# A change to a kernel

A Trainium2 kernel in raw Bass. Each change is traced through the code before it is run; then its result is given, and at the end why.

## The inputs

From the reference program:

~~~python
kernel_name = 'mk_conv_seq_d2_conv_nchw192_r2_380ab9'
~~~

The reference program's inputs, by name, type and shape:

~~~text
x: float32 [8, 96, 32, 32]
L0_conv_W_in: float32 [96, 384]
L0_conv_conv_w: float32 [192, 1, 4]
L0_conv_conv_b: float32 [192]
L0_conv_W_x: float32 [192, 38]
L0_conv_W_dt: float32 [6, 192]
L0_conv_b_dt: float32 [192]
L0_conv_A_log: float32 [192, 16]
L0_conv_D: float32 [192]
L0_conv_W_out: float32 [192, 96]
L0_conv_ln_g: float32 [96]
L0_conv_ln_b: float32 [96]
L1_conv_ln_g: float32 [96]
L1_conv_ln_b: float32 [96]
L1_conv_W_in: float32 [96, 384]
L1_conv_conv_w: float32 [192, 4]
L1_conv_conv_b: float32 [192]
L1_conv_W_xproj: float32 [192, 38]
L1_conv_W_dt: float32 [6, 192]
L1_conv_b_dt: float32 [192]
L1_conv_A_log: float32 [192, 16]
L1_conv_D: float32 [192]
L1_conv_W_out: float32 [192, 96]
~~~

## The kernel

This version passes the check below. Parts that the changes do not touch are left out, as marked.

~~~python
import itertools
import numpy as np
import concourse.bass as bass
from concourse import mybir
from contextlib import ExitStack
B, C, H, W = 8, 96, 32, 32
T = H * W
DI = 2 * C
NS = 16
RANK = C // 16
TAPS = 4
P = 128
DM = DI - P
PAIRS = B // 2
HALF = T // 2
BIG = 1.0e34
EPS = 1e-5
ROWS, FWD, BWD = "rows", "fwd", "bwd"
LAYER = {ROWS: 0, FWD: 1, BWD: 1}
TILES = 3
B_ROWS = 2 * NS
SPLIT_ROWS = B_ROWS + 2 * RANK
C_AT = 64
X_ROWS = C_AT + 2 * NS
DT_TERMS = ((0, 0), (0, 1), (1, 0), (1, 1), (0, 2), (2, 0))
# ... lines 26 to 32 stand in the diff
B_LEAD = 6
BY_POOL = {ROWS: (2, 8, 13, 17, 19, 23, 26, 30, 31, 37, 47),
           FWD: (3, 7, 9, 11, 13, 15, 16, 17, 20, 25, 27, 31, 42),
# ... lines 36 to 46 stand in the diff
for _layer in range(2):
    _cols["w_xr", _layer] = (_at, DI)
    _at += DI
    _cols["taps", _layer] = (_at, TAPS * DI)
    _at += TAPS * DI
for _layer in range(2):
# ... lines 53 to 66 stand in the diff
    for u in range(6):
        out.append((at["xr"][u], "xr_first", u))
        out.append((at["xr"][u] + 1, "xr", u))
        out.append((at["xr"][u] + 2, "silu", u))
# ... lines 71 to 85 stand in the diff
            out.append((at["z"][u] + 1, "gate", u))
    return [(s, name, kind, pair, i) for s, name, i in sorted(out, key=lambda x: x[0])]
def fills_post(kind, pair, at=None):
    t = at or POST[kind]
    out = [(t["gated"][k], "gated", k) for k in range(TILES)]
    out += [(t["w_out"][c], "w_out", c) for c in range(4)]
    if kind == ROWS:
        out += [(t["centre"][c], "centre", c) for c in range(4)]
        out += [(t["var"][c], "var", c) for c in range(8)]
        out += [(t["log"][i], "log", i) for i in range(4)]
        out += [(t["rstd"][i], "rstd", i) for i in range(4)]
        out += [(t["norm"][i], "norm", i) for i in range(4)]
# ... lines 98 to 120 stand in the diff
    def item(kind, pair, *fills):
        slots = [[] for _ in range(STEPS)]
        for f in fills:
            for s, *job in f:
                slots[s].append(tuple(job))
        return {"kind": kind, "pair": pair, "slots": slots}
    def alone(*fills):
# ... lines 128 to 165 stand in the diff
        part["step"] = step
        if part["kind"]:
            step += STEPS
        for slot in part["slots"]:
# ... lines 170 to 176 left out
def build_program(nc, x, wpack, out):
    f32, bf16 = mybir.dt.float32, mybir.dt.bfloat16
    ALU, ACT = mybir.AluOpType, mybir.ActivationFunctionType
    PARTS = plan()
    ITEMS = [p for p in PARTS if p["kind"]]
    ALL_STEPS = STEPS * len(ITEMS)
    with ExitStack() as ctx:
        sb = lambda name, shape, dt=f32: ctx.enter_context(nc.sbuf_tensor(name, shape, dt))
# ... lines 185 to 192 stand in the diff
        w_conv = sb("w_conv", [C, 2, TAPS, DI])
# ... lines 194 to 206 stand in the diff
        b_centre = sb("b_centre", [C, 1])
        w_sum = sb("w_sum", [P, 2])
        ring = sb("ring", [P, RING, T])
        c_ring = sb("c_ring", [P, C_RING, T])
# ... lines 211 to 217 stand in the diff
        b_rows = nc.dram_tensor("b_rows", (2, 2, NS, T), f32, kind="Internal").ap()
        c_rows = nc.dram_tensor("c_rows", (2, 2, NS, T), f32, kind="Internal").ap()
# ... lines 220 to 231 stand in the diff
            return ROWS if pair == PAIRS - 1 else FWD
        yv_of = lambda kind, pair, k: yv[y_name(kind, pair)][:, k, :]
        sz_of = lambda kind, pair, k: sz[y_name(kind, pair)][:, k, :]
# ... lines 235 to 245 stand in the diff
        produced = [sem(f"bank_produced_{i}") for i in range(2)]
        evacuated = [sem(f"bank_evacuated_{i}") for i in range(2)]
        K = {n: {k: sem(f"{n}_{k}") for k in LAYER} for n in (
            "skip_done", "hi_done", "mid_ready", "c_cut", "hi_ready", "bc_loaded", "dt_loaded",
            "dt_exp", "dt_logged", "dt_added", "set_ready")}
        u_done = sem("u_done_rows")
        th_ready = sem("tanh_ready")
        gated_done = {k: sem(f"gated_done_{k}") for k in (ROWS, BWD)}
        x_loaded = [sem(f"x_loaded_{i}") for i in range(2)]
        out_stored, logged, rstd_done, norm_done = sem("out_stored"), sem("logged"), sem("rstd_done"), sem("norm_done")
        affine_done, s_split, s_sums = sem("affine_done"), sem("w_dt_split"), sem("w_sums")
        unit_of = {j[:4]: j[4] for p in PARTS for slot in p["slots"] for j in slot}
        by_pool = [g % STEPS in BY_POOL[ITEMS[g // STEPS]["kind"]] for g in range(ALL_STEPS)]
        pool_steps = [g for g in range(ALL_STEPS) if by_pool[g]]
# ... lines 260 to 274 stand in the diff
        made = {"silu": "xr", "gate": "z"}
        takes = lambda name: "xr_first" if name in ("xr", "silu") else "z" if name == "gate" else name
        def unit_for(name, kind, pair, i):
            return unit_of[takes(name), kind, pair, i]
        def landed(eng, name, kind, pair, *which):
            last = {}
            for i in which:
                u = unit_for(name, kind, pair, i)
# ... lines 283 to 294 stand in the diff
        def step_at(g):
            it = ITEMS[g // STEPS]
            s = g % STEPS
            return it["kind"], it["pair"], s // NS, s % NS
        def walk(order, job, LEAD=LEAD, **phases):
            for n, part in enumerate(PARTS):
                if not part["kind"]:
                    for j in part["slots"][0]:
                        job(*j)
                    continue
                g0 = part["step"]
                if n and not PARTS[n - 1]["kind"]:
                    for phase in order:
                        if phase in LEAD:
                            for g in range(LEAD[phase]):
                                phases[phase](g0 + g)
                for s in range(STEPS):
                    for phase in order:
                        if phase == "jobs":
                            for j in part["slots"][s]:
                                job(*j)
                        elif phase in LEAD:
                            if s + LEAD[phase] < STEPS or PARTS[n + 1]["kind"]:
                                phases[phase](g0 + s + LEAD[phase])
                        else:
                            phases[phase](g0 + s)
        @block.sync
        def _(sp):
# ... lines 323 to 329 left out
            sp.dma_start(ring[0:DT_ROWS, 0:2, 0:3 * P],
                         wpack[0:DT_ROWS, _cols["w_dt", 0][0]:].rearrange("p (l c) -> p l c", l=2)).then_inc(s_w, 16)
            def job(name, kind, pair, i, unit, use):
                if name == "load":
                    dst = source(kind, pair)
                    if pair > 1:
                        if pair > 2:
                            landed(sp, "z", ROWS, pair - 1, 4, 5)
                        wait(sp, out_stored, 64 * (pair - 2))
# ... lines 339 to 399 stand in the diff
                kind, pair, k, n = step_at(g)
                if g % STEPS == 0:
                    pe.wait_ge(K["bc_loaded"][kind], BC_LOADS * (pair + 1))
                if by_pool[g]:
# ... lines 404 to 428 stand in the diff
                room(unit)
                for n, (w, m) in enumerate(terms):
                    last = nc.tensor.matmul(bank[0:rows, unit % 2, :], w, m, start=(n == 0), stop=(n == len(terms) - 1))
                last.then_inc(produced[unit % 2], 1)
            def convolve(unit, kind, pair, k, j, shifts):
                layer, src = LAYER[kind], source(kind, pair)
                if k < 2:
                    parts = [(0, P, k * 0, k)]
                else:
                    parts = [(b * DM, DM, P, b) for b in range(2)]
# ... lines 439 to 457 left out
            def job(name, kind, pair, i, unit, use):
# ... lines 459 to 486 left out
                    nc.tensor.matmul(bank[0:C, unit % 2, 0:1], col("centre")[0:C, :], col("ln")[0:C, 1:2],
                                     start=True, stop=True).then_inc(produced[unit % 2], 1)
# ... lines 489 to 496 left out
                elif name == "w_out":
                    pe.wait_ge(gated_done[kind], 3 * (pair + 1))
                    w, own = col("w_out", layer), slice(k * DM, (k + 1) * DM)
                    product(unit, C, [(w[:, 0:C], half(yv_of(kind, pair, k), j)),
                                      (w[own, C:2 * C], half(yv_of(kind, pair, 2), j)[own, :])])
                elif name == "centre":
                    pe.wait_ge(norm_done, 4 * pair + k + 1)
                    product(unit, C, [(w_centre[:, :], half(x1[:, k, :], j))])
                elif name == "var":
# ... lines 506 to 512 stand in the diff
            for layer in range(2):
# ... lines 514 to 523 stand in the diff
                m = dve_before[g]
                if m >= A_RING:
                    act.wait_ge(h_ready, dve_steps[m - A_RING] + 1)
                decay(g, a_ring[:, a_slot(g), :], a_ready)
            def look_ahead_psum(g):
                if g >= ALL_STEPS or not by_pool[g]:
                    return
                wait(act, h_ready, g - 1)
# ... lines 532 to 540 left out
            def empty(unit, last):
                last.then_inc(evacuated[unit % 2], 1)
            def job(name, kind, pair, i, unit, use):
# ... lines 544 to 546 left out
                if name == "xr":
# ... lines 548 to 554 left out
                    nc.scalar.activation(src, src, ACT.Tanh, bias=bias).then_inc(th_ready, 1)
                elif name == "skip" and kind != BWD:
                    landed(act, "silu", kind, pair, 2 * i, 2 * i + 1)
                    nc.scalar.activation(yv_of(kind, pair, i), xs[:, i, :], ACT.Identity,
                                         scale=sm[:, m_of(i), 6:7]).then_inc(K["skip_done"][kind], 1)
                elif name == "z":
                    src = full(unit)
                    table("exp_and_others")
                    nc.scalar.activation(half(sz_of(kind, pair, k), j), src, ACT.Copy)
# ... lines 564 to 593 stand in the diff
                elif name == "w_out":
                    src = full(unit)[0:C, :]
                    if kind == ROWS:
# ... lines 597 to 600 left out
                elif name == "centre":
                    src = full(unit)[0:C, :]
# ... lines 603 to 623 left out
        def _(dve):
            dve.wait_ge(s_w, 80)
            nc.vector.memset(eps[:, :], EPS)
            for layer in range(2):
                w = small[layer][:, :, 0:5]
                last = nc.vector.tensor_scalar(w, w, 0.5, None, ALU.mult)
            last.then_inc(s_halved, 1)
            def fold(layer):
                w_l = w_conv[:, layer, :, :]
                x_l = a_ring[0:C, 0:1, layer * DI:(layer + 1) * DI].to_broadcast([C, TAPS, DI])
                nc.vector.scalar_tensor_tensor(out=w_l, in0=w_l, scalar=0.5, in1=x_l, op0=ALU.mult, op1=ALU.mult).then_inc(s_taps, 1)
            fold(0)
# ... lines 636 to 647 stand in the diff
                    part = w_dt[:, layer, :, :].rearrange("p k c -> p (k c)")
                    masks = col("split")[0:DT_ROWS, :]
                    nc.vector.tensor_copy(hi, f).then_inc(s_split, 1)
                    dve.wait_ge(s_split, 4 * layer + 1)
                    nc.vector.scalar_tensor_tensor(out=f, in0=hi, scalar=masks[:, 0:1], in1=f, op0=ALU.mult, op1=ALU.add).then_inc(s_split, 1)
                    dve.wait_ge(s_split, 4 * layer + 2)
                    nc.vector.tensor_copy(hi, f).then_inc(s_split, 1)
                    dve.wait_ge(s_split, 4 * layer + 3)
                    nc.vector.scalar_tensor_tensor(out=part, in0=hi, scalar=masks[:, 1:2], in1=f, op0=ALU.mult, op1=ALU.add).then_inc(s_split, 1)
# ... lines 657 to 664 left out
                nc.vector.tensor_scalar(w_centre[:, :], col("centre")[0:C, :], col("ln")[0:C, 0:1], None, ALU.mult)
                dve.wait_ge(s_sums, 3)
                dve.wait_ge(s_nega, 2)
# ... lines 668 to 670 left out
                last = nc.vector.tensor_scalar(neg_a[:, :, :], neg_a[:, :, :], -1.0, None, ALU.mult)
                last.then_inc(s_const, 1)
            def look_ahead(g):
                if g >= ALL_STEPS:
                    return
# ... lines 676 to 685 stand in the diff
                if j == 0:
                    dve.wait_ge(K["skip_done"][kind], 3 * pair + k + 1)
                    if kind == FWD:
# ... lines 689 to 699 stand in the diff
                h = ring[:, g % RING, :]
                if by_pool[g]:
                    dve.wait_ge(a_in_psum, pool_before[g] + 1)
                    dve.wait_ge(b_made, pool_before[g] + 1)
                    a, b = b_ps[:, g % 2, :], b_ring[:, b_slot(g), :]
                else:
# ... lines 706 to 712 stand in the diff
                                             op0=ALU.mult, op1=ALU.add).then_inc(h_ready, 1)
            def take_last(g):
# ... lines 715 to 717 left out
            def job(name, kind, pair, i, unit, use):
# ... lines 719 to 735 left out
                elif name == "skip" and kind == BWD:
                    dve.wait_ge(K["skip_done"][FWD], 3 * pair + i + 1)
                    landed(dve, "silu", kind, pair, 2 * i, 2 * i + 1)
                    y = yv_of(kind, pair, i)
                    nc.vector.scalar_tensor_tensor(out=y, in0=xs[:, i, :], scalar=sm[:, m_of(i), 6:7], in1=y,
                                                   op0=ALU.mult, op1=ALU.add).then_inc(K["skip_done"][kind], 1)
                elif name == "split_hi":
# ... lines 743 to 753 stand in the diff
        @block.gpsimd
        def _(pool):
# ... lines 756 to 774 stand in the diff
                    if kind != ROWS:
                        nc.gpsimd.tensor_tensor(u, d, xs[:, i, :], ALU.mult).then_inc(K["set_ready"][kind], 1)
                        return
                    nc.gpsimd.tensor_tensor(u, d, xs[:, i, :], ALU.mult).then_inc(u_done, 1)
                    pool.wait_ge(u_done, 3 * pair + nth(i))
                    starts = d.rearrange("p (s t) -> p s t", t=W)[:, :, 0:1]
                    nc.gpsimd.memset(starts, BIG).then_inc(K["set_ready"][kind], 1)
                elif name == "gated":
                    pool.wait_ge(y_taken, 2 * (tile_of(kind, pair) + i + 1))
# ... lines 784 to 793 left out
def pack(inputs):
    wp = np.zeros((P, NCOL), np.float32)
    def put(name, layer, a, row=0, at=0):
        c = _cols[name, layer][0] + at
        wp[row:row + a.shape[0], c:c + a.shape[1]] = a
    for layer, pre in enumerate(("L0_conv_", "L1_conv_")):
        g = lambda n: np.asarray(inputs[pre + n])
        w_in, w_x, w_dt, w_out = g("W_in"), g("W_x" if layer == 0 else "W_xproj"), g("W_dt"), g("W_out")
# ... lines 802 to 806 left out
        for b in range(2):
# ... lines 808 to 810 left out
            for q in range(len(DT_TERMS)):
                put("w_dt", layer, w_dt[:, :P], RANK * (2 * q + b), b * P)
                put("w_dt", layer, w_dt[:, P:], RANK * (2 * q + b), 2 * P + b * DM)
        put("w_out", layer, w_out[:P])
# ... lines 815 to 826 stand in the diff
        for g in range(3):
            for n in range(NS):
                sel[(g * 2 + b) * NS + n, b, n] = 1.0
    split = np.zeros((DT_ROWS, 2), np.float32)
    for q, (_, g) in enumerate(DT_TERMS):
# ... lines 832 to 847 left out
~~~

## The check

Each version is built for the chip and then run in the instruction-level simulator with its race detector on. The run must end, and the outputs must be finite and agree with the reference within bounds. A version can fail by a data race, a semaphore race, a deadlock, NaN or inf, wrong values, a read of memory that it has not written, or a refusal by the build. The simulator fills memory that was never written with NaN and refuses most reads of bytes that still belong to an earlier tile.

## Change 1, to the kernel above

~~~diff
--- before.py
+++ after.py
@@ -26,7 +26,7 @@
 DT_ROWS = 2 * RANK * len(DT_TERMS)
 STEPS = TILES * NS
 RING = 6
-C_RING = 4
+C_RING = 3
 C_LEAD = 3
 A_RING = 2
 B_RING = 2
@@ -36,11 +36,11 @@
            BWD: (5, 7, 10, 11, 15, 16, 19, 21, 23, 27, 31, 33, 41, 43)}
 _cols, _at = {}, 0
 for _name, _n in [("w_z", DI), ("w_dbl", 3 * X_ROWS), ("w_out", 2 * C),
-                  ("small", 2 * 7), ("a_log", 2 * NS)]:
+                  ("small", 2 * 7), ("a_log", 3 * NS // 2)]:
     for _layer in range(2):
         _cols[_name, _layer] = (_at, _n)
         _at += _n
-for _name, _n in [("ident", P), ("mean", C), ("centre", C), ("sel", 2 * NS), ("split", 2), ("ln", 4)]:
+for _name, _n in [("stack", DM), ("mean", C), ("centre", C), ("sel", 2 * NS), ("split", 2), ("ln", 4)]:
     _cols[_name, None] = (_at, _n)
     _at += _n
 NKEPT = _at
@@ -53,14 +53,15 @@
     _cols["w_dt", _layer] = (_at, 3 * P)
     _at += 3 * P
 NCOL = _at
-PE_ORDER = ("ahead", "sum_0", "jobs", "sum_1")
+PE_ORDER = ("ahead", "sum", "jobs")
 ACT_ORDER = ("ahead_a2", "ahead_a", "jobs")
 SP_ORDER = ("ahead_b", "ahead_c", "jobs")
 POOL_ORDER = ("ahead_b", "product", "jobs")
 DVE_ORDER = ("take_0", "scan", "take_1", "ahead", "jobs", "last")
 LEAD = {"ahead": 1, "ahead_c": C_LEAD, "ahead_a": 2, "ahead_a2": 1, "ahead_b": 3}
 SP_LEAD = dict(LEAD, ahead_b=B_LEAD)
-SUM_LAG = 4
+SUM_LAG = 3
+TAKE_AT = 4
 def fills_prep(kind, pair, at=None):
     at = at or PREP
     out = []
@@ -71,15 +72,15 @@
     for k in range(TILES):
         out.append((at["skip"][k], "skip", k))
     for j in range(2):
-        for n, name in enumerate(("dbl", "split_hi", "split_mid", "split_lo")):
+        for n, name in enumerate(("dbl", "split_hi", "split_mid", "split_lo", "bc_in")):
             out.append((at["dbl"][j] + n, name, j))
-    out.append((at["dbl"][1] + 4, "bc_in", 0))
     for u in range(6):
         out.append((at["dt"][u], "dt", u))
     for k in range(TILES):
         out.append((at["exp"][k], "dt_exp", k))
         out.append((at["ln"][k], "dt_ln", k))
         out.append((at["u"][k], "u", k))
+        out.append((at["two"][k], "two", k))
     if kind != BWD:
         for u in range(6):
             out.append((at["z"][u], "z", u))
@@ -98,23 +99,23 @@
         out += [(t["affine"][i], "affine", i) for i in range(2)]
     return [(s, name, kind, pair, i) for s, name, i in sorted(out, key=lambda x: x[0])]
 PREP = dict(xr=(0, 2, 4, 6, 8, 10), skip=(14, 16, 16), dbl=(13, 16),
-            dt=(22, 23, 34, 34, 27, 26), exp=(26, 38, 31), ln=(30, 39, 33), u=(31, 42, 34),
-            z=(18, 20, 22, 24, 25, 28))
-POST = {ROWS: dict(gated=(2, 2, 7), w_out=(12, 13, 15, 17), var=(19, 20, 20, 21, 33, 34, 35, 35),
-                   log=(30, 30, 38, 39), rstd=(31, 31, 42, 44), norm=(31, 31, 43, 44), centre=(33, 33, 33, 34),
-                   affine=(44, 46)),
-        BWD: dict(gated=(0, 2, 4), w_out=(11, 12, 13, 14))}
-LATER = {"skip": (0, 1, 2), "dt": {4: 1, 5: 2, 2: 6, 3: 7},
-         "dt_exp": {2: 3, 1: 9}, "dt_ln": {2: 3, 1: 9}, "u": {2: 4, 1: 10}}
-LATER_Z = (8, 9, 10, 24, 30, 32)
-SECOND_ROWS = dict(xr=(12, 14, 16, 18, 20, 22), skip=(26, 28, 30),
-                   dbl=(25, 28), dt=(34, 35, 38, 39, 36, 37), exp=(36, 40, 38), ln=(37, 42, 39),
-                   u=(38, 43, 39), z=(36, 37, 39, 40, 41, 43))
-FAST_POST = dict(gated=(1, 2, 4), w_out=(6, 7, 9, 9), var=(7, 9, 9, 9, 17, 18, 20, 21), log=(9, 11, 20, 21),
-                 rstd=(11, 13, 22, 22), norm=(11, 13, 22, 24), centre=(14, 14, 16, 16), affine=(23, 26))
-FIRST_IMAGE = dict(xr=(28, 29, 31, 32, 34, 35), skip=(42, 43, 45),
-                   dbl=(38, 41), dt=(47, 48, 50, 52, 48, 49), exp=(49, 52, 51), ln=(51, 56, 51),
-                   u=(61, 63, 62), z=(1, 3, 5, 7, 9, 11))
+            dt=(22, 23, 34, 35, 50, 51), exp=(24, 36, 52), ln=(25, 37, 53), u=(26, 39, 55), two=(32, 48, 64),
+            z=(18, 20, 25, 26, 28, 30))
+POST = {ROWS: dict(gated=(2, 2, 8), w_out=(12, 13, 15, 17), var=(19, 20, 20, 21, 36, 37, 37, 38),
+                   log=(30, 30, 40, 40), rstd=(31, 31, 43, 44), norm=(31, 31, 43, 44), centre=(33, 33, 34, 34),
+                   affine=(45, 46)),
+        BWD: dict(gated=(0, 2, 8), w_out=(11, 12, 13, 14))}
+FIRST = dict(xr=(0, 1, 2, 3, 4, 5), skip=(48, 49, 50), dbl=(12, 13),
+             dt=(22, 23, 48, 48, 51, 52), exp=(24, 49, 53), ln=(25, 49, 53), u=(26, 50, 55), two=(27, 51, 64),
+             z=(56, 57, 58, 72, 78, 80))
+SECOND_ROWS = dict(xr=(12, 14, 16, 18, 20, 22), skip=(26, 28, 30), dbl=(25, 28),
+                   dt=(34, 35, 38, 39, 50, 51), exp=(36, 40, 52), ln=(37, 42, 53), u=(38, 43, 55), two=(39, 48, 64),
+                   z=(36, 37, 39, 40, 41, 43))
+FAST_POST = dict(gated=(1, 2, 8), w_out=(9, 10, 11, 12), var=(12, 12, 13, 13, 18, 18, 20, 21), log=(13, 14, 20, 21),
+                 rstd=(14, 15, 22, 22), norm=(14, 15, 22, 24), centre=(15, 15, 16, 17), affine=(23, 26))
+FIRST_IMAGE = dict(xr=(28, 29, 31, 32, 34, 35), skip=(42, 43, 45), dbl=(38, 41),
+                   dt=(47, 48.1, 97, 97, 99, 99), exp=(48.2, 98, 100), ln=(48.3, 98, 100), u=(48.4, 99, 102),
+                   two=(48.5, 99, 112), z=(97, 99, 101, 103, 105, 107))
 CONSTANTS = 18.5
 BANKED = {"constants", "xr_first", "z", "dbl", "dt", "w_out", "centre", "var"}
 def plan():
@@ -128,38 +129,37 @@
         jobs = sorted((x for f in fills for x in f), key=lambda x: x[0])
         return {"kind": None, "slots": [[tuple(x[1:]) for x in jobs]]}
     load = lambda pair, slot: [(slot, "load", ROWS, pair, 0)]
-    z_jobs = lambda fills, them: [x for x in fills if (x[1] in ("z", "gate")) == them]
-    now, later = load(0, -2) + load(1, -1) + [(CONSTANTS, "constants", ROWS, 0, 0)], []
-    first = dict(PREP, xr=(0, 1, 2, 3, 4, 5), dbl=(12, 13), z=LATER_Z)
-    for s, name, kind, pair, i in fills_prep(ROWS, 0, first):
-        if name in ("z", "gate"):
-            later.append((s, name, kind, pair, i))
-        elif name == "skip" or name in LATER and i in LATER[name]:
-            later.append((LATER[name][i], name, kind, pair, i))
-        else:
-            now.append((s, name, kind, pair, i))
-    later.sort(key=lambda x: x[0])
+    def cut(fills, lo, hi):
+        return [(x[0] - lo, *x[1:]) for x in fills if lo <= x[0] < hi]
+    spill = lambda fills, lo=STEPS: cut(fills, lo, lo + STEPS)
+    own = lambda fills: cut(fills, 0, STEPS)
+    first = load(0, -2) + load(1, -1) + [(CONSTANTS, "constants", ROWS, 0, 0)] + fills_prep(ROWS, 0, FIRST)
     second = fills_prep(ROWS, 1, SECOND_ROWS)
-    image = z_jobs(fills_prep(FWD, 0, FIRST_IMAGE), False)
-    first_z = z_jobs(fills_prep(FWD, 0, FIRST_IMAGE), True)
+    image = fills_prep(FWD, 0, FIRST_IMAGE)
     parts = [
-        alone(now),
-        item(ROWS, 0, later, second),
-        item(ROWS, 1, fills_post(ROWS, 0, FAST_POST), [x for x in image if x[0] < STEPS]),
-        alone([x for x in image if x[0] >= STEPS]),
+        alone(cut(first, -2, STEPS)),
+        item(ROWS, 0, spill(first), own(second)),
+        item(ROWS, 1, spill(second), fills_post(ROWS, 0, FAST_POST), own(image)),
+        alone(cut(image, STEPS, 2 * STEPS)),
     ]
+    late = spill(image, 2 * STEPS)
     for p in range(1, PAIRS):
         if p > 1:
-            parts.append(item(ROWS, p, fills_post(BWD, p - 2), fills_prep(FWD, p - 1)))
-        fills = [fills_post(ROWS, p), fills_prep(BWD, p - 1)]
-        if p == 1:
-            fills.insert(0, first_z)
+            prep = fills_prep(FWD, p - 1)
+            parts.append(item(ROWS, p, late, fills_post(BWD, p - 2), own(prep)))
+            late = spill(prep)
+        prep = fills_prep(BWD, p - 1)
+        fills = [late, fills_post(ROWS, p), own(prep)]
+        late = spill(prep)
         if p + 1 < PAIRS:
             fills.append(load(p + 1, 20))
         parts.append(item(FWD, p - 1, *fills))
-        parts.append(item(BWD, p - 1, fills_prep(ROWS, p + 1) if p + 1 < PAIRS else fills_prep(FWD, p)))
-    parts.append(item(FWD, PAIRS - 1, fills_post(BWD, PAIRS - 2), fills_prep(BWD, PAIRS - 1)))
-    parts.append(item(BWD, PAIRS - 1))
+        prep = fills_prep(ROWS, p + 1) if p + 1 < PAIRS else fills_prep(FWD, p)
+        parts.append(item(BWD, p - 1, late, own(prep)))
+        late = spill(prep)
+    prep = fills_prep(BWD, PAIRS - 1)
+    parts.append(item(FWD, PAIRS - 1, late, fills_post(BWD, PAIRS - 2), own(prep)))
+    parts.append(item(BWD, PAIRS - 1, spill(prep)))
     parts.append(alone(fills_post(BWD, PAIRS - 1)))
     step = unit = use = 0
     for part in parts:
@@ -185,8 +185,7 @@
         ps = lambda name, shape: ctx.enter_context(nc.psum_tensor(name, shape, f32))
         sem = lambda name: ctx.enter_context(nc.semaphore(name))
         wp = sb("wp", [P, NKEPT])
-        sel = sb("sel", [C, 2, NS], bf16)
-        sel_m = sb("sel_m", [C, NS, 2, P // 2], bf16)
+        sel = sb("sel", [C, 2, NS, DM], bf16)
         io = sb("io", [C, 2, T])
         x1 = sb("x1", [C, 2, T])
         scratch = sb("scratch", [C, 2, T])
@@ -194,13 +193,13 @@
         xs = sb("xs", [P, TILES, T])
         yv = {k: sb(f"yv_{k}", [P, TILES, T]) for k in (ROWS, FWD)}
         sz = {k: sb(f"sz_{k}", [P, TILES, T]) for k in (ROWS, FWD)}
-        delta_ab = sb("delta_ab", [P, 2, T])
-        u_ab = sb("u_ab", [P, 2, T])
-        delta_m = sb("delta_m", [P, 2, T])
-        u_m = sb("u_m", [P, 2, T])
+        delta_in = sb("delta_in", [P, T])
+        u_in = sb("u_in", [P, T])
+        delta = sb("delta", [P, 2, 2, T])
+        u_two = sb("u_two", [P, 2, 2, T])
         b_in = sb("b_in", [C, 2, T], bf16)
-        x_out = sb("x_out", [X_ROWS, 2, HALF])
-        parts3 = sb("parts3", [SPLIT_ROWS, 2, 3, HALF], bf16)
+        x_out = sb("x_out", [X_ROWS, HALF])
+        parts3 = sb("parts3", [SPLIT_ROWS, 3, HALF], bf16)
         dt_in = sb("dt_in", [DT_ROWS, T], bf16)
         w_dt = sb("w_dt_parts", [DT_ROWS, 2, 3, P], bf16)
         w_centre = sb("w_centre", [C, C])
@@ -211,7 +210,7 @@
         a_ring = sb("a_ring", [P, A_RING, T])
         b_ring = sb("b_ring", [P, B_RING, T])
         eps = sb("eps", [C, 1])
-        neg_a = sb("neg_a", [P, 2, 2 * NS])
+        neg_a = sb("neg_a", [P, 2, 3 * NS // 2])
         b_ps = ps("b_ps", [P, 2, T])
         y_ps = ps("y_ps", [P, T])
         bank = ps("bank", [P, 2, HALF])
@@ -220,12 +219,16 @@
         def col(name, layer=None):
             at, n = _cols[name, layer]
             return wp[:, at:at + n]
-        ident = col("ident")
+        stack = col("stack")
         small = [col("small", l).rearrange("p (m c) -> p m c", m=2) for l in range(2)]
         ordinal = {(it["kind"], it["pair"]): n for n, it in enumerate(ITEMS)}
         parity = lambda kind, pair: ordinal[kind, pair] % 2
-        delta_of = lambda kind, pair, k: delta_ab[:, k, :] if k < 2 else delta_m[:, parity(kind, pair), :]
-        u_of = lambda kind, pair, k: u_ab[:, k, :] if k < 2 else u_m[:, parity(kind, pair), :]
+        phase_of = lambda kind, pair, k: TILES * ordinal[kind, pair] + k
+        def two(buffer, g):
+            return buffer[:, g // NS % 2, g % 2, :]
+        def batch_and_block(g):
+            k, sub = g % STEPS // NS, g % 2
+            return (k, sub) if k < 2 else (sub, 2)
         def y_name(kind, pair):
             if kind == ROWS:
                 return FWD if pair == 0 else ROWS
@@ -235,11 +238,12 @@
         half = lambda ap, j: ap[:, j * HALF:(j + 1) * HALF]
         m_of = lambda k: 0 if k < 2 else 1
         squares = lambda b: scratch[:, b, :]
-        s_sel, s_w, s_const, s_nega = sem("sel_made"), sem("weights_in"), sem("constants_ready"), sem("a_made")
+        s_w, s_const, s_nega = sem("weights_in"), sem("constants_ready"), sem("a_made")
         s_halved, s_taps, taps_in = sem("small_halved"), sem("taps_folded"), sem("taps_in")
         b_ready, b_used, b_made = sem("b_ready"), sem("b_used"), sem("b_made")
         b_spread = [sem(f"b_spread_{i}") for i in range(B_RING)]
         a_in_psum = sem("a_in_psum")
+        two_loaded = [sem(f"two_loaded_{i}") for i in range(2)]
         c_spread, c_kept = [sem(f"c_spread_{i}") for i in range(C_RING)], sem("c_kept")
         a_ready, h_ready = sem("a_ready"), sem("h_ready")
         g_ready, g_summed, y_taken = sem("g_ready"), sem("g_summed"), sem("y_taken")
@@ -260,15 +264,16 @@
         dve_steps = [g for g in range(ALL_STEPS) if not by_pool[g]]
         pool_before = list(itertools.accumulate([0] + [int(x) for x in by_pool]))
         dve_before = [g - n for g, n in enumerate(pool_before)]
-        dmas = lambda g: 2 if g % STEPS // NS == 2 else 1
-        c_uses, spread = [], [0] * C_RING
+        c_load, c_last = [], []
         for g in range(ALL_STEPS):
-            spread[g % C_RING] += dmas(g)
-            c_uses.append(16 * spread[g % C_RING])
-        b_uses, spread = {}, [0] * B_RING
-        for m, g in enumerate(pool_steps):
-            spread[m % B_RING] += dmas(g)
-            b_uses[g] = 16 * spread[m % B_RING]
+            if g % 2 and g % STEPS // NS < 2:
+                c_last[-1] = g
+            else:
+                c_last.append(g)
+            c_load.append(len(c_last) - 1)
+        c_uses = lambda g: 32 * (c_load[g] // C_RING + 1)
+        c_slot = lambda g: c_load[g] % C_RING
+        b_uses = lambda g: 32 * (pool_before[g] // B_RING + 1)
         b_slot = lambda g: pool_before[g] % B_RING
         a_slot = lambda g: dve_before[g] % A_RING
         use_of = {j[:4]: j[5] for p in PARTS for slot in p["slots"] for j in slot}
@@ -283,12 +288,14 @@
                 last[u % 2] = max(last.get(u % 2, 0), u // 2 + 1)
             for b in sorted(last):
                 eng.wait_ge(evacuated[b], last[b])
-        ready_order = {k: sorted(range(TILES), key=lambda t: (PREP["u"][t], t)) for k in LAYER}
-        nth = lambda k: ready_order[ROWS].index(k) + 1
+        nth = lambda k: k + 1
         def source(kind, pair):
             return x1 if kind != ROWS or pair == 1 else io
-        BC_LOADS, DT_LOADS = 16 * 3, 16 * len(DT_TERMS)
+        BC_LOADS, DT_LOADS, TWO_LOADS = 32 * 3, 32 * len(DT_TERMS), 16 * 8
         block = ctx.enter_context(nc.Block())
+        def wait_two(eng, g):
+            q = g // NS
+            eng.wait_ge(two_loaded[q % 2], TWO_LOADS * (q // 2 + 1))
         def wait(eng, s, value):
             if value > 0:
                 eng.wait_ge(s, value)
@@ -339,61 +346,68 @@
                     for b in range(2):
                         sp.dma_start(dst[:, b, :], x[2 * pair + b]).then_inc(x_loaded[pair % 2], 16)
                 elif name == "bc_in":
-                    slot = parity(kind, pair)
-                    sp.wait_ge(K["c_cut"][kind], 2 * (pair + 1))
-                    wait(sp, g_ready, STEPS * (ordinal[kind, pair] - 1))
-                    for h in range(2):
-                        sp.dma_start(half(b_rows[slot].rearrange("b n t -> (b n) t"), h),
-                                     x_out[0:B_ROWS, h, :]).then_inc(c_kept, 16)
-                        sp.dma_start(half(c_rows[slot].rearrange("b n t -> (b n) t"), h),
-                                     x_out[C_AT:X_ROWS, h, :]).then_inc(c_kept, 16)
-                    landed(sp, "dbl", kind, pair, 0, 1)
-                    both = lambda dst: dst.rearrange("p (j t) -> p j t", j=2)
+                    slot, n = parity(kind, pair), ordinal[kind, pair]
+                    sp.wait_ge(K["c_cut"][kind], 2 * pair + i + 1)
+                    wait(sp, g_ready, STEPS * (n - 1))
+                    sp.dma_start(half(b_rows[slot].rearrange("b n t -> (b n) t"), i), x_out[0:B_ROWS, :]).then_inc(c_kept, 16)
+                    sp.dma_start(half(c_rows[slot].rearrange("b n t -> (b n) t"), i), x_out[C_AT:X_ROWS, :]).then_inc(c_kept, 16)
+                    if n:
+                        landed(sp, "dt", ITEMS[n - 1]["kind"], ITEMS[n - 1]["pair"], 4, 5)
+                    landed(sp, "dbl", kind, pair, i)
+                    for g in range(3):
+                        sp.dma_start(half(b_in[B_ROWS * g:B_ROWS * (g + 1), slot, :], i),
+                                     parts3[0:B_ROWS, g, :]).then_inc(K["bc_loaded"][kind], 16)
                     for q, (g, _) in enumerate(DT_TERMS):
-                        sp.dma_start(both(dt_in[2 * RANK * q:2 * RANK * (q + 1), :]),
-                                     parts3[B_ROWS:SPLIT_ROWS, :, g, :]).then_inc(K["dt_loaded"][kind], 16)
-                    for g in range(3):
-                        sp.dma_start(both(b_in[B_ROWS * g:B_ROWS * (g + 1), slot, :]),
-                                     parts3[0:B_ROWS, :, g, :]).then_inc(K["bc_loaded"][kind], 16)
+                        sp.dma_start(half(dt_in[2 * RANK * q:2 * RANK * (q + 1), :], i),
+                                     parts3[B_ROWS:SPLIT_ROWS, g, :]).then_inc(K["dt_loaded"][kind], 16)
+                elif name == "two":
+                    q = phase_of(kind, pair, i)
+                    wait(sp, h_ready, NS * (q - 1))
+                    sp.wait_ge(K["set_ready"][kind], 3 * pair + nth(i))
+                    for src, dst in ((delta_in, delta), (u_in, u_two)):
+                        for sub in range(2):
+                            for e in range(2):
+                                sp.dma_start(dst[e * DM:(e + 1) * DM, q % 2, sub, :],
+                                             src[sub * DM:(sub + 1) * DM, :]).then_inc(two_loaded[q % 2], 16)
                 elif name == "w_out" and kind == BWD:
                     b, j = i // 2, i % 2
                     landed(sp, name, kind, pair, i)
                     sp.dma_start(half(out[2 * pair + b], j), half(io[:, b, :], j)).then_inc(out_stored, 16)
-            def spread_row(dst, rows, k, n, landed_in):
-                if k < 2:
-                    sp.dma_start(dst, rows[k, n:n + 1, :].to_broadcast([P, T])).then_inc(landed_in, 16)
-                    return
-                for b in range(2):
-                    sp.dma_start(dst[b * DM:(b + 1) * DM, :],
-                                 rows[b, n:n + 1, :].to_broadcast([DM, T])).then_inc(landed_in, 16)
+            def spread_rows(dst, rows, g, landed_in):
+                batch, m = batch_and_block(g)[0], g % NS // 2
+                for e in range(2):
+                    sp.dma_start(dst[e * DM:(e + 1) * DM, :],
+                                 rows[batch, 2 * m + e:2 * m + e + 1, :].to_broadcast([DM, T])).then_inc(landed_in, 16)
             def look_ahead_c(g):
                 if g >= ALL_STEPS:
                     return
-                kind, pair, k, n = step_at(g)
+                kind, pair = step_at(g)[0:2]
                 if g % STEPS == 0:
                     sp.wait_ge(c_kept, 64 * (g // STEPS + 1))
-                wait(sp, g_ready, g - C_RING + 1)
-                spread_row(c_ring[:, g % C_RING, :], c_rows[parity(kind, pair)], k, n, c_spread[g % C_RING])
+                if g and c_load[g] == c_load[g - 1]:
+                    return
+                if c_load[g] >= C_RING:
+                    sp.wait_ge(g_ready, c_last[c_load[g] - C_RING] + 1)
+                spread_rows(c_ring[:, c_slot(g), :], c_rows[parity(kind, pair)], g, c_spread[c_slot(g)])
             def look_ahead_b(g):
                 if g >= ALL_STEPS:
                     return
-                kind, pair, k, n = step_at(g)
+                kind, pair = step_at(g)[0:2]
                 if g % STEPS == 0:
                     sp.wait_ge(c_kept, 64 * (g // STEPS + 1))
                 if by_pool[g]:
                     m = pool_before[g]
                     if m >= B_RING:
                         sp.wait_ge(h_ready, pool_steps[m - B_RING] + 1)
-                    spread_row(b_ring[:, b_slot(g), :], b_rows[parity(kind, pair)], k, n, b_spread[b_slot(g)])
+                    spread_rows(b_ring[:, b_slot(g), :], b_rows[parity(kind, pair)], g, b_spread[b_slot(g)])
             walk(SP_ORDER, job, SP_LEAD, ahead_b=look_ahead_b, ahead_c=look_ahead_c)
             sp.wait_ge(out_stored, 64 * PAIRS)
         @block.tensor
         def _(pe):
             pe.wait_ge(s_w, 80)
-            def pick(k, n):
-                if k < 2:
-                    return sel[:, k, n:n + 1].to_broadcast([C, P])
-                return sel_m[:, n, :, :].rearrange("p b c -> p (b c)")
+            def pick(g):
+                m = g % NS // 2
+                return sel[:, batch_and_block(g)[0], 2 * m:2 * m + 2, :].rearrange("p e c -> p (e c)")
             def look_ahead(g):
                 if g >= ALL_STEPS:
                     return
@@ -404,25 +418,25 @@
                     return
                 wait(pe, h_ready, g - 1)
                 for j in range(2):
-                    last = nc.tensor.matmul(half(b_ps[:, g % 2, :], j), pick(k, n), half(b_in[:, parity(kind, pair), :], j), start=True, stop=True)
+                    last = nc.tensor.matmul(half(b_ps[:, g % 2, :], j), pick(g), half(b_in[:, parity(kind, pair), :], j), start=True, stop=True)
                 last.then_inc(b_ready, 1)
-            def sum_half(g, j):
-                n = g % NS
-                pe.wait_ge(g_ready, g + 1)
+            def sum_half(pair_of, j):
+                n = 2 * pair_of % NS
+                pe.wait_ge(g_ready, 2 * pair_of + 2)
                 if n == 0:
-                    wait(pe, y_taken, 2 * (g // NS - 1) + j + 1)
-                nc.tensor.matmul(half(y_ps[:, :], j), ident, half(ring[:, g % RING, :], j),
-                                 start=(n == 0), stop=(n == NS - 1)).then_inc(g_summed, 1)
-            def sum_0(g):
-                if g >= SUM_LAG:
-                    sum_half(g - SUM_LAG, 0)
-            def sum_1(g):
-                if g >= SUM_LAG:
-                    sum_half(g - SUM_LAG, 1)
-                if g == ALL_STEPS - 1:
-                    for left in range(g - SUM_LAG + 1, g + 1):
-                        for j in range(2):
-                            sum_half(left, j)
+                    wait(pe, y_taken, 2 * (2 * pair_of // NS - 1) + j + 1)
+                for sub in range(2):
+                    last = nc.tensor.matmul(half(y_ps[sub * DM:(sub + 1) * DM, :], j), stack,
+                                            half(ring[:, (2 * pair_of + sub) % RING, :], j),
+                                            start=(n == 0), stop=(n == NS - 2))
+                last.then_inc(g_summed, 1)
+            def sum_at(s):
+                t = s - SUM_LAG
+                if t > 0:
+                    sum_half((t - 1) // 2, 0 if t % 2 else 1)
+                if s == ALL_STEPS - 1:
+                    for t in range(s - SUM_LAG + 1, ALL_STEPS + 1):
+                        sum_half((t - 1) // 2, 0 if t % 2 else 1)
             def room(unit):
                 wait(pe, evacuated[unit % 2], unit // 2)
             def product(unit, rows, terms):
@@ -506,7 +520,7 @@
                     c = i % 4
                     landed(pe, "w_out" if i < 4 else "centre", kind, pair, c)
                     product(unit, C, [(col("mean")[0:C, :], half(squares(c // 2), c % 2))])
-            walk(PE_ORDER, job, ahead=look_ahead, sum_0=sum_0, sum_1=sum_1)
+            walk(PE_ORDER, job, ahead=look_ahead, sum=sum_at)
         @block.scalar
         def _(act):
             act.wait_ge(s_w, 80)
@@ -514,10 +528,10 @@
                 nc.scalar.activation(neg_a[:, layer, :], col("a_log", layer), ACT.Exp).then_inc(s_nega, 1)
             act.wait_ge(s_halved, 1)
             def decay(g, dst, done):
-                kind, pair, k, n = step_at(g)
-                act.wait_ge(K["set_ready"][kind], 3 * pair + nth(k))
-                nc.scalar.activation(dst, delta_of(kind, pair, k), ACT.Exp,
-                                     scale=neg_a[:, LAYER[kind], m_of(k) * NS + n:m_of(k) * NS + n + 1]).then_inc(done, 1)
+                at = batch_and_block(g)[1] * NS // 2 + g % NS // 2
+                wait_two(act, g)
+                nc.scalar.activation(dst, two(delta, g), ACT.Exp,
+                                     scale=neg_a[:, LAYER[step_at(g)[0]], at:at + 1]).then_inc(done, 1)
             def look_ahead(g):
                 if g >= ALL_STEPS or by_pool[g]:
                     return
@@ -564,30 +578,38 @@
                     nc.scalar.activation(src, src, ACT.Tanh, scale=0.5).then_inc(th_ready, 1)
                 elif name == "dbl":
                     src = full(unit)
-                    nc.scalar.activation(x_out[:, i, :], src[0:X_ROWS, :], ACT.Copy).then_inc(K["c_cut"][kind], 1)
-                    nc.scalar.activation(parts3[:, i, 0, :], src[0:SPLIT_ROWS, :], ACT.Copy).then_inc(K["hi_ready"][kind], 1)
+                    n = ordinal[kind, pair]
+                    wait(act, c_kept, 32 * (2 * n + i))
+                    nc.scalar.activation(x_out[:, :], src[0:X_ROWS, :], ACT.Copy).then_inc(K["c_cut"][kind], 1)
+                    if i == 1:
+                        act.wait_ge(K["bc_loaded"][kind], BC_LOADS * pair + BC_LOADS // 2)
+                        act.wait_ge(K["dt_loaded"][kind], DT_LOADS * pair + DT_LOADS // 2)
+                    elif n:
+                        before = ITEMS[n - 1]
+                        act.wait_ge(K["bc_loaded"][before["kind"]], BC_LOADS * (before["pair"] + 1))
+                        act.wait_ge(K["dt_loaded"][before["kind"]], DT_LOADS * (before["pair"] + 1))
+                    nc.scalar.activation(parts3[:, 0, :], src[0:SPLIT_ROWS, :], ACT.Copy).then_inc(K["hi_ready"][kind], 1)
                 elif name == "constants":
                     empty(unit, nc.scalar.activation(b_centre[:, :], full(unit)[0:C, 0:1], ACT.Copy))
                     act.wait_ge(s_const, 1)
                 elif name == "split_mid":
                     act.wait_ge(K["hi_done"][kind], 2 * pair + i + 1)
                     u = unit_for("dbl", kind, pair, i)
-                    nc.scalar.activation(parts3[:, i, 1, :], bank[0:SPLIT_ROWS, u % 2, :], ACT.Copy).then_inc(K["mid_ready"][kind], 1)
+                    nc.scalar.activation(parts3[:, 1, :], bank[0:SPLIT_ROWS, u % 2, :], ACT.Copy).then_inc(K["mid_ready"][kind], 1)
                 elif name == "dt":
                     src = full(unit)
-                    if k < 2 and ordinal[kind, pair]:
-                        upto = STEPS * (ordinal[kind, pair] - 1) + NS * (k + 1)
-                        act.wait_ge(b_used, dve_before[upto])
-                        wait(act, b_made, pool_before[upto])
+                    q = phase_of(kind, pair, k)
+                    if q and j == 0:
+                        wait_two(act, NS * (q - 1))
                     bias = sm[:, m_of(k), 5:6]
-                    nc.scalar.activation(half(u_of(kind, pair, k), j), src, ACT.Relu, bias=bias)
-                    empty(unit, nc.scalar.activation(half(delta_of(kind, pair, k), j), src, ACT.Abs, bias=bias))
+                    nc.scalar.activation(half(u_in[:, :], j), src, ACT.Relu, bias=bias)
+                    empty(unit, nc.scalar.activation(half(delta_in[:, :], j), src, ACT.Abs, bias=bias))
                 elif name == "dt_exp":
-                    d = delta_of(kind, pair, i)
+                    d = delta_in[:, :]
                     landed(act, "dt", kind, pair, 2 * i, 2 * i + 1)
                     nc.scalar.activation(d, d, ACT.Exp, scale=-1.0).then_inc(K["dt_exp"][kind], 1)
                 elif name == "dt_ln":
-                    d = delta_of(kind, pair, i)
+                    d = delta_in[:, :]
                     table("natural_log_exp_and_others")
                     act.wait_ge(K["dt_exp"][kind], 3 * pair + nth(i))
                     nc.scalar.activation(d, d, ACT.Ln, bias=1.0).then_inc(K["dt_logged"][kind], 1)
@@ -636,12 +658,9 @@
             dve.wait_ge(taps_in, 16)
             fold(1)
             def constants():
-                nc.vector.tensor_copy(sel[:, :, :], col("sel")[0:C, :].rearrange("p (b n) -> p b n", b=2)).then_inc(s_sel, 1)
-                dve.wait_ge(s_sel, 1)
+                picks = col("sel")[0:C, :].rearrange("p (b n o) -> p b n o", b=2, o=1)
                 for b in range(2):
-                    last = nc.vector.tensor_copy(sel_m[:, :, b, :],
-                                                 sel[:, b, :].rearrange("p (n o) -> p n o", o=1).to_broadcast([C, NS, P // 2]))
-                last.then_inc(s_sel, 1)
+                    nc.vector.tensor_copy(sel[:, b, :, :], picks[:, b, :, :].to_broadcast([C, NS, DM]))
                 for layer in range(2):
                     f = ring[0:DT_ROWS, layer, 0:3 * P]
                     hi = ring[0:DT_ROWS, 2 + layer, 0:3 * P // 2].bitcast(bf16)
@@ -676,10 +695,10 @@
                 kind, pair, k, n = step_at(g)
                 if by_pool[g]:
                     return
-                dve.wait_ge(K["set_ready"][kind], 3 * pair + nth(k))
+                wait_two(dve, g)
                 dve.wait_ge(b_ready, dve_before[g] + 1)
                 b = b_ps[:, g % 2, :]
-                nc.vector.tensor_tensor(b, u_of(kind, pair, k), b, ALU.mult).then_inc(b_used, 1)
+                nc.vector.tensor_tensor(b, two(u_two, g), b, ALU.mult).then_inc(b_used, 1)
             def take(tile, j):
                 it = ITEMS[tile // TILES]
                 kind, pair, k = it["kind"], it["pair"], tile % TILES
@@ -689,11 +708,11 @@
                         dve.wait_ge(K["skip_done"][BWD], 3 * pair + k + 1)
                     if kind == BWD:
                         dve.wait_ge(y_taken, 2 * (tile - TILES + 1))
-                dve.wait_ge(g_summed, 2 * NS * (tile + 1) - 1 + j)
+                dve.wait_ge(g_summed, NS * (tile + 1) - 1 + j)
                 y = half(yv_of(kind, pair, k), j)
                 nc.vector.tensor_tensor(y, y, half(y_ps[:, :], j), ALU.add).then_inc(y_taken, 1)
             def take_at(g, j):
-                if g % NS == SUM_LAG and g >= NS:
+                if g % NS == TAKE_AT and g >= NS:
                     take(g // NS - 1, j)
             def scan(g):
                 kind, pair, k, n = step_at(g)
@@ -706,7 +725,7 @@
                     dve.wait_ge(a_ready, dve_before[g] + 1)
                     dve.wait_ge(b_used, dve_before[g] + 1)
                     a, b = a_ring[:, a_slot(g), :], b_ps[:, g % 2, :]
-                wait(dve, g_summed, 2 * (g - RING + 1))
+                wait(dve, g_summed, 2 * ((g - RING) // 2 + 1))
                 if kind == BWD:
                     a, b, h = a[:, ::-1], b[:, ::-1], h[:, ::-1]
                 nc.vector.tensor_tensor_scan(out=h, data0=a, data1=b, initial=0.0,
@@ -743,11 +762,11 @@
                     u = unit_for("dbl", kind, pair, i)
                     dve.wait_ge(K["hi_ready"][kind], 2 * pair + i + 1)
                     v = bank[0:SPLIT_ROWS, u % 2, :]
-                    nc.vector.tensor_tensor(v, v, parts3[:, i, 0, :], ALU.subtract).then_inc(K["hi_done"][kind], 1)
+                    nc.vector.tensor_tensor(v, v, parts3[:, 0, :], ALU.subtract).then_inc(K["hi_done"][kind], 1)
                 elif name == "split_lo":
                     u = unit_for("dbl", kind, pair, i)
                     dve.wait_ge(K["mid_ready"][kind], 2 * pair + i + 1)
-                    nc.vector.tensor_tensor(parts3[:, i, 2, :], bank[0:SPLIT_ROWS, u % 2, :], parts3[:, i, 1, :],
+                    nc.vector.tensor_tensor(parts3[:, 2, :], bank[0:SPLIT_ROWS, u % 2, :], parts3[:, 1, :],
                                             ALU.subtract).then_inc(evacuated[u % 2], 1)
             walk(DVE_ORDER, job, ahead=look_ahead, take_0=lambda g: take_at(g, 0), take_1=lambda g: take_at(g, 1),
                  scan=scan, last=take_last)
@@ -756,19 +775,18 @@
             def look_ahead(g):
                 if g >= ALL_STEPS or not by_pool[g]:
                     return
-                kind, pair, k, n = step_at(g)
-                pool.wait_ge(K["set_ready"][kind], 3 * pair + nth(k))
-                pool.wait_ge(b_spread[b_slot(g)], b_uses[g])
+                wait_two(pool, g)
+                pool.wait_ge(b_spread[b_slot(g)], b_uses(g))
                 b = b_ring[:, b_slot(g), :]
-                nc.gpsimd.tensor_tensor(b, u_of(kind, pair, k), b, ALU.mult).then_inc(b_made, 1)
+                nc.gpsimd.tensor_tensor(b, two(u_two, g), b, ALU.mult).then_inc(b_made, 1)
             def product(g):
                 pool.wait_ge(h_ready, g + 1)
-                pool.wait_ge(c_spread[g % C_RING], c_uses[g])
+                pool.wait_ge(c_spread[c_slot(g)], c_uses(g))
                 r = ring[:, g % RING, :]
-                nc.gpsimd.tensor_tensor(r, r, c_ring[:, g % C_RING, :], ALU.mult).then_inc(g_ready, 1)
+                nc.gpsimd.tensor_tensor(r, r, c_ring[:, c_slot(g), :], ALU.mult).then_inc(g_ready, 1)
             def job(name, kind, pair, i, unit, use):
                 if name == "u":
-                    d, u = delta_of(kind, pair, i), u_of(kind, pair, i)
+                    d, u = delta_in[:, :], u_in[:, :]
                     pool.wait_ge(K["dt_logged"][kind], 3 * pair + nth(i))
                     nc.gpsimd.tensor_tensor(d, d, u, ALU.add).then_inc(K["dt_added"][kind], 1)
                     pool.wait_ge(K["dt_added"][kind], 3 * pair + nth(i))
@@ -815,12 +833,14 @@
         for b in range(2):
             put("w_out", layer, w_out[P:], b * DM, C)
         rows = np.concatenate([g("conv_w").reshape(DI, TAPS), g("conv_b")[:, None], g("b_dt")[:, None], g("D")[:, None]], axis=1)
-        for name, a in (("small", rows), ("a_log", g("A_log"))):
-            put(name, layer, a[:P])
-            put(name, layer, a[P:], 0, a.shape[1])
-            put(name, layer, a[P:], DM, a.shape[1])
+        put("small", layer, rows[:P])
+        put("small", layer, rows[P:], 0, rows.shape[1])
+        put("small", layer, rows[P:], DM, rows.shape[1])
+        for block in range(3):
+            for e in range(2):
+                put("a_log", layer, g("A_log")[block * DM:(block + 1) * DM, e::2], e * DM, block * NS // 2)
         put("ln", None, np.stack([g("ln_g"), g("ln_b")], axis=1), 0, 2 * layer)
-    put("ident", None, np.eye(P, dtype=np.float32))
+    put("stack", None, np.concatenate([np.eye(DM, dtype=np.float32)] * 2))
     put("mean", None, np.full((C, C), 1.0 / C, np.float32))
     sel = np.zeros((C, 2, NS), np.float32)
     for b in range(2):
~~~

### Trace

1. The diff, hunk by hunk.
 - `C_RING` goes from 4 to 3, the `a_log` columns from 32 to 24, and `ident` becomes `stack` with 64 columns.
 - `PE_ORDER` has one `sum` phase, `SUM_LAG` is 3 and `TAKE_AT` is 4.
 - `bc_in` is now made once per `dbl` half, at `dbl[j] + 4`. A new job `two` appears.
 - The schedules `PREP`, `POST`, `FIRST`, `SECOND_ROWS`, `FAST_POST` and `FIRST_IMAGE` and the `plan()` spill logic are rewritten.
 - The buffers `sel`, `delta_in`, `u_in`, `delta`, `u_two`, `x_out` (one half), `parts3` (one half) and `neg_a` change shape or are new.
 - The semaphores `two_loaded`, `c_uses` and `b_uses` are new or recounted. `BC_LOADS` is 96, `DT_LOADS` 192 and `TWO_LOADS` 128.
 - SP: `bc_in`, `two`, `spread_rows`. PE: `pick`, `sum_half`, `sum_at`.
 - ACT: `decay`, `dbl` with waits on `c_kept`, `bc_loaded` and `dt_loaded`, and `dt` with `wait_two`.
 - DVE: constants, look-ahead, take, scan, split. Pool: look-ahead, product, `u`. `pack` follows the new layout.

2. Does the state-pair layout agree across its users? `two` copies `src[sub*DM:(sub+1)*DM]` to partitions `e*DM`. `batch_and_block(g)` gives batch k and block `sub` for k < 2, and batch `sub` and block 2 for k = 2. `pack` places `A_log[block, e::2]` at row `e*DM`, column `block*8`, and `decay` reads column `block*8 + g%16//2`. Spread rows and `pick` both take states 2m+e. These agree.

3. PE sums. At s=4, t=1: pair 0, half 0. At s=5, t=2: pair 0, half 1. A middle trip, s=18, t=15, gives pair 7, half 0, which is sum 15, and s=19 gives sum 16. `take(0,0)` waits for 15 and `take(0,1)` for 16. Pair 8, half 0, at s=20 waits `y_taken` 1, which `take_0` at DVE step 20 supplies. At the last s the loop covers t = ALL-3..ALL, the last being the final pair's half 1. Counts match. The halves of `y_ps` are separate 2 KiB banks, so a take of one half beside a sum into the other meets no bank collision.

4. Ring reuse. `scan(6)` waits 2*((0)//2+1) = 2, `scan(7)` 2 and `scan(8)` 4. Each covers the pair that held the slot. For g < 6 the value is at most 0 and is skipped. The reuse is ordered by `wait(dve, g_summed, ...)`.

5. C loads. For k < 2 the odd step shares the even step's load; for k = 2 each step loads its own. Every load is two DMAs, so 32 per use, as `c_uses` says. Slot reuse waits for `g_ready` of `c_last` three loads back. For k = 2 at s=32 that means `g_ready` for product(32), whose row was issued at s=29. No cycle comes from there.

6. `two` counts: two sources, two `sub`, two `e`, so 8 DMAs or 128. Overwriting buffer q%2 waits `h_ready` NS*(q-1), which is the end of phase q-2. `dt` of the next tile waits for the copy out of `delta_in`. In `FIRST`, `dt` i=2 sits at 48 and `two` i=0 at 27 in the opening part, so this holds.

7. Now `parts3`, which holds one half only. Can ACT start half 1 before half 0 has left? The lines in `dbl` for i == 1 are `act.wait_ge(K["bc_loaded"][kind], BC_LOADS * pair + BC_LOADS // 2)` and the same for `dt_loaded`, so 48 and 96 for pair 0. Overwriting is guarded. The question becomes who supplies those increments, and whether ACT must do anything for them.

8. The supplier is SP's `bc_in` i=0. It waits `c_cut` 1 (given by ACT's `dbl` 0), issues two `c_kept` DMAs, skips the `dt` wait since n = 0, then runs `landed(sp, "dbl", kind, pair, 0)`. That is a wait on the evacuated count of `dbl` 0's bank. In the printed code this bank is released only by `split_lo`, through `.then_inc(evacuated[u % 2], 1)`. ACT's `dbl` branch has no `empty`.

9. `split_lo` 0 on DVE waits `mid_ready` 1. That comes from ACT's `split_mid` 0, `nc.scalar.activation(parts3[:, 1, :], ...)`. So the chain is ACT `split_mid` 0, DVE `split_lo` 0, SP `bc_in` 0, `bc_loaded` 48, ACT `dbl` 1. It is sound only if ACT issues `split_mid` 0 before `dbl` 1.

10. Order in the opening part. `FIRST` has `dbl=(12, 13)`. The jobs sit at: `dbl` 0 at 12; `split_hi` 0 and `dbl` 1 at 13; `split_mid` 0 and `split_hi` 1 at 14; `split_lo` 0 and `split_mid` 1 at 15; `bc_in` 0 at 16. `alone` sorts on the slot and `walk` calls the jobs in that order on each engine. ACT therefore meets `dbl` 1 (13) before `split_mid` 0 (14).

11. By hand on ACT: `dbl` 0 writes `x_out` and `parts3[:, 0]`, giving `c_cut` 1 and `hi_ready` 1. `dbl` 1 waits `c_kept` 32, which SP supplies before its `landed`, then writes `x_out`, giving `c_cut` 2. It then waits `bc_loaded[rows]` >= 48, whose value is 0. SP stands in `landed` for `dbl` 0. DVE has done `split_hi` 0, and next meets `split_hi` 1, which waits `hi_ready` 2, also behind ACT's wait. Nobody can move.

12. Could another increment open `landed`? It asks for u//2+1 evacuations of that bank, and the PE reuses the bank for unit u+2 only after `room` sees the same count. Later units cannot release it. The cycle is closed.

13. The other schedules, briefly. `PREP` has `dbl=(13, 16)`, so `split_mid` 0 is at 15, before `dbl` 1 at 16, but `bc_in` 0 is at SP slot 17. In a BWD item SP's `ahead_b` at s=17 handles g=23. With `B_RING` 2 it waits `h_ready` for pool step 19. ACT has decayed at most step 18 when it stands in `dbl` 1 at slot 16, and that `dbl` waits on SP's `bc_in` 0. This is a second cycle, met much later.

14. Weighing. Layout, counts and ring reuse hold on the printed lines. The first fault is in the opening part: ACT's in-order stream puts `dbl` 1's wait ahead of `split_mid` 0, on which that wait depends. It holds on every schedule and precedes any scan or output. The forecast is a deadlock.

Verdict before the run: it deadlocks (chance of passing: 3 in 100).

### Result

The version deadlocked.

~~~text
DeadlockException: Deadlock detected!
simulate(): machine quiescent with 24 timeline(s) still parked — deadlock:
  core 0 I-14074: parked on SemWait { wait: SyncWait { sync_type: semaphore, id: 151, ant_name: Some("dt_logged_rows"), wait_mode: sem_ge_imm, wait_value: Some(1), wait_reg: None }, receive_overhead_ns: 35 }
  core 0 I-2499: parked on SemWait { wait: SyncWait { sync_type: semaphore, id: 125, ant_name: Some("bank_evacuated_0"), wait_mode: sem_ge_imm, wait_value: Some(4), wait_reg: None }, receive_overhead_ns: 29 }
  core 0 I-66: parked on SemWait { wait: SyncWait { sync_type: semaphore, id: 125, ant_name: Some("bank_evacuated_0"), wait_mode: sem_ge_imm, wait_value: Some(4), wait_reg: None }, receive_overhead_ns: 0 }
  core 0 I-6761: parked on SemWait { wait: SyncWait { sync_type: semaphore, id: 142, ant_name: Some("bc_loaded_rows"), wait_mode: sem_ge_imm, wait_value: Some(48), wait_reg: None }, receive_overhead_ns: 4 }
  core 0 I-9906: parked on SemWait { wait: SyncWait { sync_type: semaphore, id: 139, ant_name: Some("hi_ready_rows"), wait_mode: sem_ge_imm, wait_value: Some(2), wait_reg: None }, receive_overhead_ns: 7 }
[cut]
~~~

## Trying a fix

Step 11 found this cycle: `bc_loaded_rows` at 48 is ACT in `dbl` 1, `hi_ready_rows` at 2 DVE in `split_hi` 1, and `bank_evacuated_0` at 4 the unreleased bank of `dbl` 0. `split_mid` 0 must come first; step 13's BWD cycle needs SP's `bc_in` earlier.

~~~diff
--- before.py
+++ after.py
@@ -74,5 +74,5 @@
     for j in range(2):
         for n, name in enumerate(("dbl", "split_hi", "split_mid", "split_lo", "bc_in")):
-            out.append((at["dbl"][j] + n, name, j))
+            out.append((at["dbl"][j] + min(n, 3), name, j))
     for u in range(6):
         out.append((at["dt"][u], "dt", u))
@@ -106,5 +106,5 @@
                    affine=(45, 46)),
         BWD: dict(gated=(0, 2, 8), w_out=(11, 12, 13, 14))}
-FIRST = dict(xr=(0, 1, 2, 3, 4, 5), skip=(48, 49, 50), dbl=(12, 13),
+FIRST = dict(xr=(0, 1, 2, 3, 4, 5), skip=(48, 49, 50), dbl=(12, 15),
              dt=(22, 23, 48, 48, 51, 52), exp=(24, 49, 53), ln=(25, 49, 53), u=(26, 50, 55), two=(27, 51, 64),
              z=(56, 57, 58, 72, 78, 80))
~~~

In the opening part `split_mid` 0 at 14 and `split_lo` 0 at 15 now precede `dbl` 1 and `split_hi` 1. In `PREP`, SP reaches `bc_in` 0 at slot 16, so `ahead_b` has only reached 22: BWD step 21 waits for scan 16, which DVE can finish while ACT stands in `dbl` 1. Counts and buffers stay. The risk is a race or another cycle in the rewritten schedules, hidden until now. Chance of passing: 72 in 100.

The patched version deadlocked.

~~~text
DeadlockException: Deadlock detected!
simulate(): machine quiescent with 49 timeline(s) still parked — deadlock:
  core 0 I-10650: parked on SemWait { wait: SyncWait { sync_type: semaphore, id: 161, ant_name: Some("tanh_ready"), wait_mode: sem_ge_imm, wait_value: Some(31), wait_reg: None }, receive_overhead_ns: 7 }
  core 0 I-10652: parked on DeviceAcquire { device: Engine { engine: DVE, component: WAIT_STAGE }, role: OTHER, parts: DeviceParts { mask: 65535, mode: 0 } }
  core 0 I-10655: parked on DeviceAcquire { device: Engine { engine: DVE, component: WAIT_STAGE }, role: OTHER, parts: DeviceParts { mask: 65535, mode: 0 } }
  core 0 I-14508: parked on SemWait { wait: SyncWait { sync_type: semaphore, id: 119, ant_name: Some("h_ready"), wait_mode: sem_ge_imm, wait_value: Some(100), wait_reg: None }, receive_overhead_ns: 8 }
[cut]
~~~

### A second try, on top of the first

The first fault is gone; the run shows another that it hid. Through pair 0's FWD preparation, tanhs number 12 + 12 + 6 = 30, so `tanh_ready` 31 is its first z, in item 2's slot 1. `h_ready` 100 is Pool's `product(99)`, slot 3. PE's units there are BWD's `xr_first` 0, `dt` 2, `dt` 3, z 0. `dt` 3 needs the first one's bank, likely freed by DVE's `silu` at slot 2. ACT meets `dt` 3 before z 0 and `xr` 0, and DVE waits for z 0's tanh: a cycle. `FIRST_IMAGE`'s new 97 set it off; its 99 repeats it with `dt` 5, `xr_first` 1 and `silu` at slot 4. Both `dt` pairs must precede the even slots' convolutions, with `two` 1 between. The message is cut after four entries.

~~~diff
--- before.py
+++ after.py
@@ -115,6 +115,6 @@
                  rstd=(14, 15, 22, 22), norm=(14, 15, 22, 24), centre=(15, 15, 16, 17), affine=(23, 26))
 FIRST_IMAGE = dict(xr=(28, 29, 31, 32, 34, 35), skip=(42, 43, 45), dbl=(38, 41),
-                   dt=(47, 48.1, 97, 97, 99, 99), exp=(48.2, 98, 100), ln=(48.3, 98, 100), u=(48.4, 99, 102),
-                   two=(48.5, 99, 112), z=(97, 99, 101, 103, 105, 107))
+                   dt=(47, 48.1, 96, 96, 98, 98), exp=(48.2, 97, 100), ln=(48.3, 97, 100), u=(48.4, 98, 102),
+                   two=(48.5, 98, 112), z=(97, 99, 101, 103, 105, 107))
 CONSTANTS = 18.5
 BANKED = {"constants", "xr_first", "z", "dbl", "dt", "w_out", "centre", "var"}
~~~

`dt` 2 and 3 now precede `xr_first` 0. At slot 2, `dt` 4 and 5 need the banks of `xr_first` 0 and z 0, whose ACT work ended in slot 1 and whose DVE work stands at slot 2. `two` 1 needs `u` 1, which Pool makes after `product(2)`; nothing there waits for ACT's slot 2. `PREP` spaces its spilled `dt` safely. Later schedules and races remain unseen. Chance of passing: 72 in 100.

The patched version passed the check.

The pass confirms both cures together; the `min(n, 3)` hunk was not tested alone, and the patched version was not run on a chip. The opening's `dbl` 1 now stands two slots later. The second try's tanh count and bank release rest on left-out `xr`, `silu` and `gate` lines. Its message, as cut, shows waits of DVE and Pool only; where PE and ACT stood was traced through the code. Its "must precede" is too strong: spacing the `dt` units apart as `PREP` does, with `z` moved as well, was also open. Moving `z` alone would not do, since ACT would still meet `dt` 3 before `xr` 0.

## Why change 1 failed

Two rules come from the code. A wait must not stand ahead, in its own engine's stream, of the job that feeds it. Before the change `x_out[:, i, :]` and `parts3[:, i, ...]` had a place for each half, so ACT's `dbl` 1 needed no wait for SP.

The two banks add a rule: a unit needs the bank of the unit two before it, so an engine must not stop at a unit whose bank is freed by work that it still has to feed later in its stream. Before the change the image's `dt` slots, 47 to 52, came before the item that holds `z` and the next `xr`. No `dt` then stood between a convolution and its `xr`. That `silu` frees the convolution's bank is likely, as those lines are left out. If ACT's `xr` freed it instead, the cycle would stand all the same, since `xr` 0 too comes after `dt` 3 on ACT.

The cycles lie in the program's own semaphores, and the Trainium skill's page on debugging hangs names unsatisfiable waits as a cause, so a chip would hang too (not run).

The trace in hindsight. The forecast was right. Step 10 decided it, with steps 8 and 9, which hold; the printed waits bear out steps 11 and 12. Step 5 closes with "No cycle comes from there" after one worked trip; the first run stops too early to settle that, but the patched version keeps those C loads and passes. Step 13's second cycle recounts correctly but was not run: the patched version keeps `PREP` at `dbl=(13, 16)` and moves `bc_in` 0 to 16, where `ahead_b` has reached only 22. Step 1 calls `c_uses` and `b_uses` semaphores; they are functions that give the values to wait for. The trace did not look for the cycle of `FIRST_IMAGE`'s `dt` at 97 and 99 with the convolutions and their `xr` and `silu`, which the first try uncovered.

To carry over. When a staging buffer is cut to one half and a wait for its drain is added, list the jobs of the draining chain and check that each one on the waiting engine is issued before that wait, in every schedule table. Check also that no job of the chain, on any engine, stands behind a wait that needs later work of the waiting engine. Do the same for the two banks wherever jobs are moved into another item's slots.
